# A change to a kernel

A Trainium2 kernel in raw Bass for eight cores. Each change is traced through the code before it is run; then its result is given, and at the end why.

## The inputs

From the reference program:

~~~python
kernel_name = 'mk_audio_tower_d1_tok_audfeat512_r4_67791e'
~~~

The reference program's inputs, by name, type and shape, before any split over the cores:

~~~text
x: float32 [32, 375, 128]
L0_tok_qkv_w: float32 [128, 384]
L0_tok_qkv_b: float32 [384]
L0_tok_out_w: float32 [128, 128]
L0_tok_out_b: float32 [128]
L0_tok_ffn_w1: float32 [128, 512]
L0_tok_ffn_b1: float32 [512]
L0_tok_ffn_w2: float32 [512, 128]
L0_tok_ffn_b2: float32 [128]
L0_tok_n1_g: float32 [128]
L0_tok_n1_b: float32 [128]
L0_tok_n2_g: float32 [128]
L0_tok_n2_b: float32 [128]
L0_tok_conv_w: float32 [128, 128, 3]
L0_tok_conv_b: float32 [128]
L0_tok_cn_g: float32 [128]
L0_tok_cn_b: float32 [128]
L0_attn_Wq: float32 [64, 128]
L0_attn_Wk: float32 [64, 128]
L0_attn_Wv: float32 [128, 128]
L0_attn_log_lambda: float32 [1]
L0_ffn_Wr: float32 [128, 8]
L0_ffn_br: float32 [8]
L0_ffn_W1: float32 [8, 128, 512]
L0_ffn_b1: float32 [8, 512]
L0_ffn_W2: float32 [8, 512, 128]
L0_ffn_b2: float32 [8, 128]
~~~

## The kernel

This version passes the check below. Parts that the changes do not touch are left out, as marked.

~~~python
from contextlib import ExitStack
import concourse.bass as bass
import numpy as np
from concourse import mybir
ALU = mybir.AluOpType
ACT = mybir.ActivationFunctionType
AX = mybir.AxisListType
F32 = mybir.dt.float32
F32R = mybir.dt.float32r
U32 = mybir.dt.uint32
NCORES = 8
BATCHES, N, C = 32, 375, 128
B = BATCHES // NCORES
G = 2
BG = B // G
H, DK = 8, 16
HP = H // 2
TOP = max(1, min(int(N * 0.25), N - 1))
S = 96
NE = N + 1
NT, TP = 3, 125
TILES = H * NT
FF = 512
NF = FF // 128
NP = (N + 1) // 2
PT_, PR = 2, 94
D2 = 64
E = 8
VW = DK + 1
OW = H * (C + DK)
CHOOSE_BANKS = (0, 2)
HIDDEN_BANKS = ((6, 7, 1), (6, 7, 1, 3, 4, 5))
OUTPUT_BANKS = ((0,), (0, 2))
GATE_LOADS = ((0, 1), (1, 4), (4, E))
EPS = 1e-5
BIG = 3.0e38
SELF_SLOT = S - 1
NSEL = 6
RING = 5
CF, CK = 6, 19
K_BM, K_TOK = 0, H * S
K_ROW, K_M = K_TOK + NT + 1, K_TOK + NT + 1 + NE
K_E8, K_END = K_M + 2, K_M + 2 + E
P_ID, P_W, P_BQ, P_END = 0, 128, 128 + 3 * C, 129 + 3 * C
ORDER = (
    "a0 a0 a0 a0 a0 s0 s0 a0 s0 s0 a0 s0 s0 s0 a1 s0 a1 s0 s0 a1 s0 a1 s0 s1 s1 a1 s1 s1 a1 s1 s1 a1 s1 s1 s1 s1 s1 "
    "s1 a2 c0 a2 a2 a2 c0 c0 c0 s2 a2 c0 a2 s2 c0 a2 s2 c0 s2 a3 a3 c0 c0 c0 c0 a3 s2 a3 a3 s2 a3 s2 s2 a3 c0 s2 s2 "
# ... lines 48 to 55 left out
def run_in_order(stages):
    at = {}
    for word in ORDER.split():
        make = stages.get(word[0])
        if make is None:
            continue
        if word not in at:
            at[word] = make(int(word[1:]))
        next(at[word], None)
    for word, steps in at.items():
        for _ in steps:
            raise ValueError(f"ORDER leaves steps of {word}")
def shape_constants():
    k = np.zeros((128, K_END), np.float32)
    p = np.arange(128)
    col = np.arange(H * S)
    k[:, K_BM:K_BM + H * S] = (p[:, None] // DK == col // S) & (col % S < TOP)
    k[:, K_TOK:K_TOK + NT] = p[:, None] + TP * np.arange(NT)[None]
    k[:, K_ROW:K_ROW + NE] = np.arange(NE)[None]
    k[:, K_M] = p == SELF_SLOT
    k[:, K_M + 1] = p != SELF_SLOT
    k[:, K_E8:K_E8 + E] = np.arange(E)[None]
    return k
def stacking():
    channel, row = np.arange(2 * DK)[:, None], np.arange(128)[None]
    same = (channel // DK == row // (4 * DK)) & (channel % DK == row % DK)
    copy = row % (4 * DK) // DK
    blocks = [same & ((copy < 2) == high) for high in (True, False)]
    for h in range(2):
        blocks += [same & (row // (4 * DK) == h) & ((copy % 2 == 0) == high) for high in (True, False)]
    return np.concatenate(blocks, axis=1).astype(np.float32)
def audio_tower(nc, a, out):
    with ExitStack() as ctx:
        def sb(name, shape, dt=F32):
            return ctx.enter_context(nc.sbuf_tensor(name, shape, dt))
        def passing(shapes, dt=F32R):
            with ExitStack() as place_of:
                return [place_of.enter_context(nc.sbuf_tensor(name, shape, *(own or [dt]))) for name, shape, *own in shapes]
        def sem(name):
            return ctx.enter_context(nc.semaphore(name))
        idx_dram = nc.dram_tensor("top_idx_scratch", [B * H, S], F32, kind="Internal").ap()
        max_dram = nc.dram_tensor("top_max_scratch", [B * H, S], F32, kind="Internal").ap()
        gate_dram = nc.dram_tensor("gate_scratch", [G, E, BG * NP], F32, kind="Internal").ap()
        early = sb("early", [128, P_END])
        ident = early[:, P_ID:P_ID + 128]
        wqkv = early[:, P_W:P_W + 3 * C]
        minus_id = sb("minus_id", [128, 128], F32R)
        kc = sb("shape_consts", [128, K_END])
        bqT = early[:, P_BQ:P_BQ + 1]
        bv_bc = sb("bv_bc", [128, C])
# ... lines 106 to 118 left out
        euler = sb("euler", [128, 1])
        wr = sb("wr", [128, E])
        br_bc = sb("br_bc", [128, E])
        sel_f, = passing([("stacking_loaded", [128, HP * NSEL * 128])], F32)
        pick, = passing([("pick", [128, NT, H * S])])
        mw1, = passing([("mw1", [128, E, FF])], F32)
        mw1_lo = sb("mw1_lo", [128, E, FF], F32R)
# ... lines 126 to 135 left out
        rest_of_x = sb("rest_of_x", [128, B * (NT * C + 2 * NE) - E * NF * C])
        xsum = sb("xsum", [128, B])
        xneg = sb("xneg", [128, B])
        parts = passing([(f"{n}_part{u}", [128, NE]) for n in "qk" for u in range(2)])
        parts = {n: parts[2 * k:2 * k + 2] for k, n in enumerate("qk")}
        h2nT = [sb(f"h2nT{g}", [128, BG * NP]) for g in range(G)]
        gateT = [sb(f"gateT{g}", [128, BG * NP])[0:E] for g in range(G)]
        q_stack, k_stack = passing([("q_stack", [128, RING, NE]), ("k_stack", [128, RING, 2, NE])])
        mw1_hi = sb("mw1_hi", [128, E, FF], F32R)
        h2n_hi, h2n_lo = ([sb(f"h2n_{n}0", [128, BG * NP], F32R)] for n in ("hi", "lo"))
        rest_of_stacks = sb("rest_of_stacks", [128, 3 * RING * NE - E * FF - 2 * BG * NP])
        maxes = sb("maxes", [128, B, H * NT])
        mrow, mwork = (sb(f"choose_rows{u}", [BG * H, N])[:] for u in range(2))
        top_v = sb("top_v", [BG * H, S])
# ... lines 150 to 152 left out
        idx_col = sb("idx_col", [S, B * H])
        xmean = sb("xmean", [128, S])
        vmean = [sb(f"vmean{w}", [S, C]) for w in range(2)]
        sel_r, = passing([("stacking", [128, HP, NSEL, 128])])
        qraw, q_hi0, q_hi1, q_lo0, q_lo1, idx_bc, r1, *keys, v0, v1, qsel = passing(
            [("qraw", [128, NT, C], F32)] + [(f"q_{n}{w}", [128, NT, C], F32R) for n in ("hi", "lo") for w in range(2)]
            + [("idx_bc", [128, H * S], F32), ("r1", [128, NT, C], F32)]
            + [(f"kTc{w}{u}", [128, N], F32) for w in range(2) for u in range(2)]
            + [(f"v{w}", [128, NT, H * VW], F32) for w in range(2)] + [("qsel", [128, H * S], F32)])
        q_hi, q_lo, kTc, v = [q_hi0, q_hi1], [q_lo0, q_lo1], [keys[0:2], keys[2:4]], [v0, v1]
# ... lines 163 to 187 left out
        def both(name, shape, dt=F32):
            return [sb(f"{name}{w}", shape, dt) for w in range(2)]
        x1T = both("x1T", [128, N])
        hT = both("hT", [128, NF, N])
        after = [(hT[w][:].rearrange("p f n -> p (f n)"), NT * C, N + 2) for w in range(2)]
# ... lines 193 to 223 left out
        ps = ctx.enter_context(nc.psum_tensor("ps", [128, 8, 512], F32))
        s_x = sem("s_x_loaded")
        s_w0 = sem("s_weights_of_phase_A_loaded")
        s_w = sem("s_weights_loaded")
        s_w1 = sem("s_experts_first_weights_loaded")
        s_set = sem("s_constants_set")
        s_sel = sem("s_stacking_loaded")
        s_sel_ready = sem("s_stacking_rounded")
        s_minus = sem("s_minus_identity")
        s_lam = sem("s_lambda")
        s_lam_done = sem("s_lambda_scales")
        s_e = sem("s_euler")
        s_end = sem("s_zero_columns")
        A = {n: sem("A_" + n) for n in
             "x_turned xT xneg xcT q_proj k_proj q_hi k_hi q_rem k_rem q_lo k_lo q_pair k_pair q_stack k_stack scores maxed".split()}
        T = {n: sem("T_" + n) for n in "turned rows idx_ready idx_turned idx_col stored chain".split()}
        Hd = {n: sem("H_" + n) for n in "k_proj kTc xmean vmean vmean_out q_proj v_proj q_raw q_hi q_lo v_rows xb".split()}
        names = ("idx_loaded nm_loaded pick place gathered qsel "
# ... lines 242 to 246 left out
        W = {n: sem("B_" + n) for n in names}
        M = {n: sem("M_" + n) for n in "w1_hi w1_lo w2_hi w2_lo hidden relu low y weighed summed gates0 gates1 gates2 out_turned out_ready out_stored".split()}
        chain_f = [sem(f"dve_chain_attention{w}") for w in range(2)]
        chain_k = [sem(f"dve_chain_rest{w}") for w in range(2)]
        early_loads = [
            (early[:, 0:P_W], a["early"][:, 0:P_W]), (early[:, P_W:P_END], a["early"][:, P_W:P_END]),
        ]
        loads = [
            (kc[:], a["consts"]),
            (bv_bc[:], a["v_b"].to_broadcast([128, C])), (bo_bc[:], a["out_b"].to_broadcast([128, C])),
            (lam[:, 0:1], a["log_lambda"].to_broadcast([128, 1])),
            (wo[:], a["out_w"]),
# ... lines 259 to 268 left out
        NLOADS = 16 * len(loads)
        NSET = 20
        xd = a["x"].rearrange("b (t p) c -> b p t c", p=TP)
        od = out.rearrange("b (t p) c -> p b t c", p=PR)
        idx_flat = idx_dram.rearrange("(b h) s -> b (h s)", h=H)
        max_flat = max_dram.rearrange("(b h) s -> b (h s)", h=H)
        def score_bank(n):
            return n % 4 if n < TILES * BG else 2 + n % 2
        def rest_banks(i):
            return (2, 3) if i % 2 == 0 else (4, 5)
        block = ctx.enter_context(nc.Block())
        @block.sync
        def _(sp):
            def x_load(b):
                sp.dma_start(x[0:TP, b], xd[b]).then_inc(s_x, 16)
            x_load(0)
            for dst, src in early_loads:
                sp.dma_start(dst, src).then_inc(s_w0, 16)
            sp.wait_ge(s_sel, 1)
            for p in range(HP):
                rows = slice(2 * DK * p, 2 * DK * p + 2 * DK)
                sp.dma_start(sel_f[rows, NSEL * 128 * p:NSEL * 128 * p + NSEL * 128], a["stacking"]).then_inc(s_sel, 16)
            for b in range(1, B):
                sp.wait_ge(s_x, 16 * b)
                x_load(b)
            for dst, src in loads:
                sp.dma_start(dst, src).then_inc(s_w, 16)
            def choose(g):
                for _ in range(S // 8 + 1):
                    yield
                rows = slice(BG * H * g, BG * H * g + BG * H)
                sp.wait_ge(T["idx_ready"], g + 1)
                sp.dma_start(idx_dram[rows], top_if[:]).then_inc(T["stored"], 16)
                sp.dma_start(max_dram[rows], top_r[:]).then_inc(T["stored"], 16)
                yield
            def attention(b):
                sp.wait_ge(T["stored"], 2 * 16 * (b // BG + 1))
                if b:
                    sp.wait_ge(W["pick"], b)
                else:
                    sp.wait_ge(A["k_pair"], HP * B)
                sp.dma_start(idx_bc[0:TP], idx_flat[b:b + 1].to_broadcast([TP, H * S])).then_inc(W["idx_loaded"], 16)
                yield
                if b:
                    sp.wait_ge(W["s2"], 2 * b)
                else:
                    sp.wait_ge(s_set, NSET)
                for half, row in ((0, 64), (1, 0)):
                    sp.dma_start(qsel[row:row + 1, 384 * half:384 * half + 384],
                                 max_flat[b:b + 1, 384 * half:384 * half + 384]).then_inc(W["nm_loaded"], 16)
                yield
                if b == B - 1:
                    sp.wait_ge(W["gathered"], B)
                    sp.dma_start(mw1[:], a["W1"].rearrange("e p f -> p e f")).then_inc(s_w1, 16)
                for _ in range(2, 8):
                    yield
            def load_gates(g):
                sp.wait_ge(W["gate_out"], 16 * BG * (g + 1))
                if g == 0:
                    sp.wait_ge(W["scattered"], B)
                for k, (first, end) in enumerate(GATE_LOADS):
                    if g:
                        sp.wait_ge(M["weighed"], E * (g - 1) + end)
                    sp.dma_start(gate_bc[:, first:end],
                                 gate_dram[g:g + 1, first:end].to_broadcast([128, end - first, BG * NP])
                                 ).then_inc(M[f"gates{k}"], 16)
            def rest(i):
                for _ in range(17):
                    yield
                sp.wait_ge(W["gateT"], i + 1)
                g, w = divmod(i, BG)
                sp.dma_start(gate_dram[g, :, NP * w:NP * w + NP], gateT[g][:, NP * w:NP * w + NP]).then_inc(W["gate_out"], 16)
                if g and w == BG - 1:
                    load_gates(g)
                yield
            def experts(g):
                if g == 0:
                    load_gates(g)
                for _ in range(4 * E + 2):
                    yield
                sp.wait_ge(M["out_ready"], g + 1)
                for w in range(BG):
                    sp.dma_start(od[:, BG * g + w], h2[g][0:PR, w]).then_inc(M["out_stored"], 16)
                yield
            run_in_order({"c": choose, "f": attention, "k": rest, "m": experts})
            sp.wait_ge(M["out_stored"], 16 * B)
        @block.tensor
        def _(pe):
            mm = nc.tensor.matmul
            tr = nc.tensor.transpose
            def project(b):
                if b == 0:
                    pe.wait_ge(s_w0, 16 * len(early_loads))
                pe.wait_ge(s_x, 16 * (b + 1))
                if b:
                    pe.wait_ge(A["k_stack"], HP * b)
                for t in range(NT):
                    last = tr(ps[:, 4, TP * t:TP * t + TP], x[0:TP, b, t, :], ident[0:TP, 0:TP])
                last.then_inc(A["x_turned"], 1)
                yield
                pe.wait_ge(s_end, 1 + B)
                pe.wait_ge(A["xT"], b + 1)
                if b:
                    pe.wait_ge(A["q_lo"], b)
                    pe.wait_ge(A["k_lo"], b)
                mm(ps[:, 5, 0:NE], wqkv[:, 0:C], xT[:, b, :], start=True, stop=True).then_inc(A["q_proj"], 1)
                pe.wait_ge(A["xcT"], b + 1)
                mm(ps[:, 6, 0:NE], wqkv[:, C:2 * C], xcT[b][:], start=True, stop=True).then_inc(A["k_proj"], 1)
                yield
                if b == 0:
                    pe.wait_ge(s_minus, 1)
                for n, bank in (("q", 5), ("k", 6)):
                    pe.wait_ge(A[n + "_hi"], b + 1)
                    mm(ps[:, bank, 0:NE], minus_id[:], parts[n][0][:], start=False, stop=True,
                       skip_group_check=True).then_inc(A[n + "_rem"], 1)
                yield
                if b == 0:
                    pe.wait_ge(s_sel_ready, 1)
                for p in range(HP):
                    for n, banks in (("q", (7,)), ("k", (4, 5))):
                        if HP * b + p:
                            pe.wait_ge(A[n + "_stack"], HP * b + p)
                        pe.wait_ge(A[n + "_lo"], b + 1)
                        for k, bank in enumerate(banks, start=("q", "k").index(n)):
                            for part in range(2):
                                last = mm(ps[:, bank, 0:NE], sel_r[:, p, 2 * k + part, :], parts[n][part][:],
                                          start=(part == 0), stop=(part == 1))
                        last.then_inc(A[n + "_pair"], 1)
                    yield
            def scores(b):
                for i in range(TILES):
                    n = TILES * b + i
                    back = 4 if b < BG else 2
                    if n >= back:
                        pe.wait_ge(A["maxed"], n - back + 1)
                    h, t = divmod(i, NT)
                    pair = HP * b + h // 2
                    pe.wait_ge(A["q_stack"], pair + 1)
                    pe.wait_ge(A["k_stack"], pair + 1)
                    mm(ps[0:TP, score_bank(n), 0:NE], q_stack[:, pair % RING, TP * t:TP * t + TP],
                       k_stack[:, pair % RING, h % 2, :], start=True, stop=True).then_inc(A["scores"], 1)
                    if i % 2:
                        yield
            def choose(g):
                pe.wait_ge(A["maxed"], TILES * BG * (g + 1))
                for t in range(NT):
                    last = tr(ps[0:BG * H, CHOOSE_BANKS[g], TP * t:TP * t + TP],
                              maxes[0:TP, BG * g:BG * g + BG, t:H * NT:NT].rearrange("p b h -> p (b h)"), ident[0:TP, 0:TP])
                last.then_inc(T["turned"], 1)
                for _ in range(S // 8 + 2):
                    yield
            def rows_of_qv(b):
                if b == 0:
                    pe.wait_ge(s_w, NLOADS)
                pe.wait_ge(A["k_stack"], HP * B)
                if b:
                    pe.wait_ge(Hd["q_raw"], b)
                    pe.wait_ge(Hd["q_hi"], b)
                    pe.wait_ge(Hd["v_rows"], b)
                mm(ps[:, 4, 0:N], wqkv[:, C:2 * C], xcT[b][:, 0:N], start=True, stop=True).then_inc(Hd["k_proj"], 1)
                pe.wait_ge(Hd["xmean"], b + 1)
                mm(ps[0:S, 5, 0:C], xmean[:], wqkv[:, 2 * C:3 * C], start=True, stop=True).then_inc(Hd["vmean"], 1)
                yield
                pe.wait_ge(Hd["kTc"], b + 1)
                for t in range(NT):
                    last = mm(ps[0:TP, 4, C * t:C * t + C], xT[:, b, TP * t:TP * t + TP], wqkv[:, 0:C], start=True, stop=True)
                last.then_inc(Hd["q_proj"], 1)
                pe.wait_ge(Hd["vmean_out"], b + 1)
                for t in range(NT):
                    last = mm(ps[0:TP, 5, C * t:C * t + C], xT[:, b, TP * t:TP * t + TP], wqkv[:, 2 * C:3 * C], start=True, stop=True)
                last.then_inc(Hd["v_proj"], 1)
                yield
            def attention(b):
                w = b % 2
                yield
                if b == 0:
                    pe.wait_ge(T["rows"], 1)
                else:
                    pe.wait_ge(W["e2"], 2 * b)
                pe.wait_ge(Hd["q_hi"], b + 1)
                pe.wait_ge(Hd["q_lo"], b + 1)
                pe.wait_ge(W["pick"], b + 1)
                if b % BG == 0:
                    pe.wait_ge(T["idx_ready"], b // BG + 1)
                    tr(ps[0:S, 0, 384:384 + BG * H], top_if[:], ident[0:BG * H, 0:BG * H]).then_inc(T["idx_turned"], 1)
                for half in range(2):
                    for t in range(NT):
# ... lines 456 to 464 left out
                for t in range(NT):
                    for half in range(2):
                        if t:
                            pe.wait_ge(W[f"e{t - 1}"], 2 * b + half + 1)
                        mm(ps[0:TP, half, 0:384], kTc[w][half][:, TP * t:TP * t + TP],
                           qsel[:, 384 * half:384 * half + 384], start=True, stop=True).then_inc(W[f"s{t}"], 1)
                    yield
                pe.wait_ge(W["e2"], 2 * (b + 1))
                pe.wait_ge(Hd["v_rows"], b + 1)
                if b:
                    pe.wait_ge(W["r1"], b)
                else:
                    pe.wait_ge(A["q_stack"], HP * B)
                for h in range(H):
                    for t in range(NT):
                        last = mm(ps[0:S, 7, VW * h:VW * h + VW], ex[0:TP, t, S * h:S * h + S],
# ... lines 481 to 483 left out
                pe.wait_ge(W["on"], b + 1)
                pe.wait_ge(W["place"], b + 1)
                if b == 0:
                    pe.wait_ge(A["k_lo"], B)
                else:
                    pe.wait_ge(W["attnT"], b)
                for h in range(H):
# ... lines 491 to 501 left out
            def rest(i):
                w = i % 2
                X, Y = rest_banks(i)
# ... lines 505 to 507 left out
                elif i == 0:
                    pe.wait_ge(T["rows"], G)
                else:
                    for n in ("q_raw", "q_hi", "v_rows"):
# ... lines 512 to 659 left out
        def _(act):
            fn = nc.scalar.activation
            def table_ahead(k, f):
                fn(unused[:, k:k + 1], mhalf[:, 0:1], f)
            act.wait_ge(s_set, 1)
            table_ahead(1, ACT.Exp)
            def project(b):
                if b == 0:
                    act.wait_ge(s_w0, 16 * len(early_loads))
                act.wait_ge(A["x_turned"], b + 1)
                fn(xT[:, b, 0:N], ps[:, 4, 0:N], ACT.Identity, accum_out=xsum[:, b:b + 1]).then_inc(A["xT"], 1)
                act.wait_ge(A["xT"], b + 1)
                fn(xneg[:, b:b + 1], xsum[:, b:b + 1], ACT.Copy, scale=-1.0 / N).then_inc(A["xneg"], 1)
                act.wait_ge(A["xneg"], b + 1)
                fn(xcT[b][:, 0:N], ps[:, 4, 0:N], ACT.Identity, bias=xneg[:, b:b + 1]).then_inc(A["xcT"], 1)
                yield
                if b:
                    act.wait_ge(A["q_pair"], HP * b)
                    act.wait_ge(A["k_pair"], HP * b)
                act.wait_ge(A["q_proj"], b + 1)
                fn(parts["q"][0][:], ps[:, 5, 0:NE], ACT.Identity, bias=bqT).then_inc(A["q_hi"], 1)
                act.wait_ge(A["k_proj"], b + 1)
                fn(parts["k"][0][:], ps[:, 6, 0:NE], ACT.Copy).then_inc(A["k_hi"], 1)
                yield
                act.wait_ge(A["q_rem"], b + 1)
                fn(parts["q"][1][:], ps[:, 5, 0:NE], ACT.Identity, bias=bqT).then_inc(A["q_lo"], 1)
                act.wait_ge(A["k_rem"], b + 1)
                fn(parts["k"][1][:], ps[:, 6, 0:NE], ACT.Copy).then_inc(A["k_lo"], 1)
                yield
                for pair in range(HP * b, HP * b + HP):
                    if pair >= RING:
                        act.wait_ge(A["scores"], 2 * NT * (pair - RING + 1))
                    act.wait_ge(A["q_pair"], pair + 1)
                    fn(q_stack[:, pair % RING, :], ps[:, 7, 0:NE], ACT.Copy).then_inc(A["q_stack"], 1)
                    act.wait_ge(A["k_pair"], pair + 1)
                    fn(k_stack[:, pair % RING], ps[:, 4:6, 0:NE], ACT.Copy).then_inc(A["k_stack"], 1)
                    yield
            def part_weights(k):
                e = k % E
                if k == 0:
                    act.wait_ge(s_w1, 16)
                    act.wait_ge(A["scores"], TILES * B)
                if k == E:
                    act.wait_ge(W["r1"], B)
                if k < E:
                    fn(mw1_hi[:, e, :], mw1[:, e, :], ACT.Copy).then_inc(M["w1_hi"], 1)
                else:
                    fn(mw2_hi[:, e], mw2[:, e], ACT.Copy).then_inc(M["w2_hi"], 1)
                yield
            def rows_of_qv(b):
                w = b % 2
                if b == 0:
                    act.wait_ge(s_set, NSET)
                if b:
                    act.wait_ge(Hd["vmean"], b)
                fn(xmean[:], mean_w[:], ACT.Copy, scale=xsum[:, b:b + 1]).then_inc(Hd["xmean"], 1)
                if b >= 2:
                    act.wait_ge(W["s2"], 2 * (b - 1))
                act.wait_ge(Hd["k_proj"], b + 1)
                for u in range(2):
                    last = fn(kTc[w][u][64 * u:64 * u + 64], ps[64 * u:64 * u + 64, 4, 0:N], ACT.Copy)
                last.then_inc(Hd["kTc"], 1)
                if b >= 2:
                    act.wait_ge(W["on"], b - 1)
                act.wait_ge(Hd["vmean"], b + 1)
                fn(vmean[w][:], ps[0:S, 5, 0:C], ACT.Copy).then_inc(Hd["vmean_out"], 1)
                yield
                act.wait_ge(Hd["q_proj"], b + 1)
                if b:
                    act.wait_ge(Hd["q_lo"], b)
                fn(qraw[0:TP].rearrange("p t c -> p (t c)"), ps[0:TP, 4, 0:NT * C], ACT.Copy).then_inc(Hd["q_raw"], 1)
                if b >= 2:
                    act.wait_ge(W["gathered"], b - 1)
                fn(q_hi[w][0:TP].rearrange("p t c -> p (t c)"), ps[0:TP, 4, 0:NT * C], ACT.Copy).then_inc(Hd["q_hi"], 1)
                act.wait_ge(Hd["v_proj"], b + 1)
                if b >= 2:
                    act.wait_ge(W["av"], b - 1)
                for t in range(NT):
                    last = fn(v[w][0:TP, t, 0:H * VW].rearrange("p (h c) -> p h c", c=VW)[:, :, 0:DK],
                              ps[0:TP, 5, C * t:C * t + C].rearrange("p (h c) -> p h c", c=DK), ACT.Copy)
                last.then_inc(Hd["v_rows"], 1)
                yield
# ... lines 742 to 759 left out
            def rest(i):
                w = i % 2
                X, Y = rest_banks(i)
# ... lines 763 to 819 left out
            def experts(g):
                halves = (range(NF // 2), range(NF // 2, NF))
                def relu(e, fs):
                    done = E * g + e
                    if fs[0] == 0 and done >= 2:
                        act.wait_ge(M["y"], 2 * (done - 1))
                        act.wait_ge(M["low"], 2 * (done - 1))
                    for f in fs:
                        act.wait_ge(M["hidden"], NF * done + f + 1)
                        bank, bias = ps[:, HIDDEN_BANKS[g][(NF * e + f) % len(HIDDEN_BANKS[g])], 0:BG * NP], mb1[:, NF * e + f:NF * e + f + 1]
                        fn(mh_hi[e % 2][:, f, :], bank, ACT.Relu, bias=bias)
                        fn(mh[e % 2][:, f, :], bank, ACT.Relu, bias=bias).then_inc(M["relu"], 1)
                if g == 0:
                    act.wait_ge(W["xn1"], B)
# ... lines 834 to 845 left out
        def _(pool):
            g_ = nc.gpsimd
            g_.memset(mhalf[:], -0.5).then_inc(s_set, 1)
            g_.memset(xT[:, :, N:NE], 0.0).then_inc(s_end, 1)
            for u in range(B):
                g_.memset(xcT[u][:, N:NE], 0.0).then_inc(s_end, 1)
            g_.memset(mean_w[:], 1.0 / N).then_inc(s_set, 1)
            g_.memset(qsel[:], 0.0).then_inc(s_set, 1)
            g_.memset(ones_f[:], 1.0).then_inc(s_set, 1)
            for w in range(2):
                for u in range(2):
                    g_.memset(kTc[w][u][:], 0.0).then_inc(s_set, 1)
                g_.memset(v[w][:], 0.0).then_inc(s_set, 1)
                g_.memset(cp[w][:], -BIG).then_inc(s_set, 1)
                g_.memset(ka[w][:], 1.0).then_inc(s_set, 1)
            g_.memset(euler[:], float(np.e)).then_inc(s_e, 1)
            pool.wait_ge(s_e, 1)
            pool.wait_ge(s_set, 14)
            for w in range(2):
                g_.memset(kTc[w][0][64:65, :], 1.0).then_inc(s_set, 1)
                g_.memset(kTc[w][1][0:1, :], 1.0).then_inc(s_set, 1)
                pool.wait_ge(s_set, 16 + 3 * w)
                for t in range(NT):
# ... lines 869 to 871 left out
            for u in range(2):
                g_.memset(opad[u][:].bitcast(F32), 0.0).then_inc(s_lam, 1)
            pool.wait_ge(s_w, NLOADS)
            pool.wait_ge(s_e, 1)
            g_.tensor_tensor(lam[:, 1:2], euler[:], lam[:, 0:1], ALU.pow).then_inc(s_lam, 1)
            def root(k, u, b, rows, nt):
                pool.wait_ge(W[f"veps{k}"], b + 1)
                g_.tensor_tensor(rstd[u][0:rows, 0:nt], veps[u][0:rows, 0:nt], mhalf[0:rows, 0:nt], ALU.pow).then_inc(W[f"rstd{k}"], 1)
            def rows_of_qv(b):
                w = b % 2
                pool.wait_ge(A["x_turned"], b + 1)
                g_.tensor_tensor(x[0:TP, b], x[0:TP, b], bo_bc[0:TP, None, :].to_broadcast([TP, NT, C]), ALU.add).then_inc(Hd["xb"], 1)
                yield
                pool.wait_ge(Hd["q_raw"], b + 1)
                pool.wait_ge(Hd["q_hi"], b + 1)
                g_.tensor_tensor(q_lo[w][0:TP].rearrange("p t c -> p (t c)"), qraw[0:TP].rearrange("p t c -> p (t c)"),
                                 q_hi[w][0:TP].bitcast(F32).rearrange("p t c -> p (t c)"), ALU.subtract).then_inc(Hd["q_lo"], 1)
                yield
# ... lines 890 to 927 left out
            def part_weights(k):
                e = k % E
                if k < E:
                    pool.wait_ge(M["w1_hi"], e + 1)
                    g_.tensor_tensor(mw1_lo[:, e, :], mw1[:, e, :], mw1_hi[:, e, :].bitcast(F32), ALU.subtract).then_inc(M["w1_lo"], 1)
                else:
                    pool.wait_ge(M["w2_hi"], e + 1)
                    g_.tensor_tensor(mw2_lo[:, e], mw2[:, e], mw2_hi[:, e].bitcast(F32), ALU.subtract).then_inc(M["w2_lo"], 1)
                yield
            def experts(g):
                def low(e, half):
                    done, fs = E * g + e, slice(NF // 2 * half, NF // 2 * half + NF // 2)
                    if half == 0 and done >= 2:
                        pool.wait_ge(M["y"], 2 * (done - 1))
                    pool.wait_ge(M["relu"], NF * done + NF // 2 * (half + 1))
                    g_.tensor_tensor(mh_lo[e % 2][:, fs, :], mh[e % 2][:, fs, :], mh_hi[e % 2][:, fs, :].bitcast(F32),
                                     ALU.subtract).then_inc(M["low"], 1)
# ... lines 945 to 956 left out
        def _(dve):
            vv = nc.vector
            cnt = [0]
            vv.memset(sel_f[:], 0.0).then_inc(s_sel, 1)
            dve.wait_ge(s_w0, 16 * len(early_loads))
            vv.tensor_scalar(minus_id[:], ident, -1.0, None, ALU.mult).then_inc(s_minus, 1)
            dve.wait_ge(s_sel, 1 + 16 * HP)
            vv.tensor_copy(sel_r[:].rearrange("p a b c -> p (a b c)"), sel_f[:]).then_inc(s_sel_ready, 1)
            def single(ins):
                cnt[0] += 1
                ins.then_inc(T["chain"], 1)
                dve.wait_ge(T["chain"], cnt[0])
            def scores(b):
                for i in range(TILES):
                    n = TILES * b + i
                    dve.wait_ge(A["scores"], n + 1)
                    vv.tensor_reduce(maxes[0:TP, b, i:i + 1], ps[0:TP, score_bank(n), 0:N], AX.X, ALU.max).then_inc(A["maxed"], 1)
                    if i % 2:
                        yield
            def choose(g):
                dve.wait_ge(T["turned"], g + 1)
                vv.tensor_copy(mrow, ps[0:BG * H, CHOOSE_BANKS[g], 0:N]).then_inc(T["rows"], 1)
                dve.wait_ge(T["rows"], g + 1)
                yield
                src = mrow
                for r in range(S // 8):
                    t8 = top_v[:, 8 * r:8 * r + 8]
                    single(vv.max(t8, src))
                    dst = mwork if src is mrow else mrow
                    last = vv.max_index(top_i[:, 8 * r:8 * r + 8], t8, src)
                    if r < S // 8 - 1:
                        last = vv.match_replace(dst, t8, src, -BIG)
                        src = dst
                    single(last)
                    yield
                if g:
                    dve.wait_ge(T["stored"], 2 * 16 * g)
                    dve.wait_ge(T["idx_turned"], g)
                single(vv.tensor_copy(top_if[:], top_i[:]))
                vv.memset(top_if[:, TOP:S], -1.0)
                single(vv.memset(top_v[:, TOP:S], 0.0))
                vv.tensor_scalar(top_r[:], top_v[:], -1.0, None, ALU.mult).then_inc(T["idx_ready"], 1)
                if g:
                    yield
                    return
                dve.wait_ge(s_lam, 3)
                single(vv.tensor_scalar(lam[:, 1:2], lam[:, 1:2], 0.001, None, ALU.max))
                single(vv.tensor_tensor(lam[:, 2:3], lam[:, 1:2], lam[:, 1:2], ALU.mult))
                single(vv.tensor_scalar(lam[:, 1:2], lam[:, 2:3], 2.0, None, ALU.mult))
                single(vv.reciprocal(lam[:, 2:3], lam[:, 1:2]))
                vv.tensor_scalar(lam[:, 3:4], lam[:, 2:3], -1.0, None, ALU.mult).then_inc(s_lam_done, 1)
                yield
            def chained(at, sem_):
                k = [0]
                def link(ins):
                    k[0] += 1
                    ins.then_inc(sem_, 1)
                    dve.wait_ge(sem_, at + k[0])
                return link, k
            def moments(b, link, u, src, rows, nt, n):
                for t in range(nt):
                    last = vv.bn_stats(st[u][0:rows, t, :], src(t))
                link(last)
                for t in range(nt):
                    last = vv.bn_aggr(mv[u][0:rows, t, :], st[u][0:rows, t, :])
                last.then_inc(W[f"aggr{n}"], 1)
                dve.wait_ge(W[f"aggr{n}"], b + 1)
                vv.tensor_scalar(veps[u][0:rows, 0:nt], mv[u][0:rows, 0:nt, 1], EPS, None, ALU.add).then_inc(W[f"veps{n}"], 1)
            def norm(b, link, u, src, dst, rows, nt, n):
                moments(b, link, u, src, rows, nt, n)
                dve.wait_ge(W[f"rstd{n}"], b + 1)
                for t in range(nt):
                    last = vv.tensor_scalar(dst(t), src(t), mv[u][0:rows, t, 0:1], rstd[u][0:rows, t:t + 1],
                                            ALU.subtract, ALU.mult)
                return last
# ... lines 1032 to 1090 left out
            def rest(i):
                w = i % 2
                u = 1 + w
                X, Y = rest_banks(i)
# ... lines 1095 to 1202 left out
def kernel(**inputs):
# ... lines 1204 to 1208 left out
    tok = {k[4:]: v for k, v in w.items() if k.startswith("tok_")}
    att = {k[5:]: v for k, v in w.items() if k.startswith("attn_")}
    moe = {k[4:]: v for k, v in w.items() if k.startswith("ffn_")}
    laid = {
        "early": _np.concatenate([_np.eye(128, dtype=_np.float32), tok["qkv_w"], tok["qkv_b"][:C, None]], axis=1),
        "stacking": stacking(),
        "consts": shape_constants(),
        "v_b": tok["qkv_b"][2 * C:].reshape(1, C),
        "out_w": tok["out_w"],
# ... lines 1218 to 1240 left out
    for name, value in (("x", x[:B]), *laid.items()):
        aps[name] = nc.dram_tensor(f"in_{name}", value.shape, _mybir.dt.from_np(value.dtype), kind="ExternalInput").ap()
    out = nc.dram_tensor("out_0", (B, NP, C), _mybir.dt.float32, kind="ExternalOutput").ap()
# ... lines 1244 to 1249 left out
~~~

## The check

Each version is built for the chip and then run in the instruction-level simulator with its race detector on. The run must end, and the outputs must be finite and agree with the reference within bounds. A version can fail by a data race, a semaphore race, a deadlock, NaN or inf, wrong values, a read of memory that it has not written, or a refusal by the build. The simulator fills memory that was never written with NaN and refuses most reads of bytes that still belong to an earlier tile.

## Change 1, to the kernel above

~~~diff
--- before.py
+++ after.py
@@ -14,12 +14,13 @@
 G = 2
 BG = B // G
 H, DK = 8, 16
-HP = H // 2
+QG, QH = 2, 4
 TOP = max(1, min(int(N * 0.25), N - 1))
 S = 96
 NE = N + 1
 NT, TP = 3, 125
 TILES = H * NT
+PAIRS = TILES // 2
 FF = 512
 NF = FF // 128
 NP = (N + 1) // 2
@@ -35,13 +36,11 @@
 EPS = 1e-5
 BIG = 3.0e38
 SELF_SLOT = S - 1
-NSEL = 6
-RING = 5
 CF, CK = 6, 19
 K_BM, K_TOK = 0, H * S
 K_ROW, K_M = K_TOK + NT + 1, K_TOK + NT + 1 + NE
 K_E8, K_END = K_M + 2, K_M + 2 + E
-P_ID, P_W, P_BQ, P_END = 0, 128, 128 + 3 * C, 129 + 3 * C
+P_ID, P_WQ, P_WK, P_BQ, P_B4, P_END = 0, 128, 128 + QG * 128, 128 + 2 * QG * 128, 129 + 2 * QG * 128, 129 + 2 * QG * 128 + QG
 ORDER = (
     "a0 a0 a0 a0 a0 s0 s0 a0 s0 s0 a0 s0 s0 s0 a1 s0 a1 s0 s0 a1 s0 a1 s0 s1 s1 a1 s1 s1 a1 s1 s1 a1 s1 s1 s1 s1 s1 "
     "s1 a2 c0 a2 a2 a2 c0 c0 c0 s2 a2 c0 a2 s2 c0 a2 s2 c0 s2 a3 a3 c0 c0 c0 c0 a3 s2 a3 a3 s2 a3 s2 s2 a3 c0 s2 s2 "
@@ -76,14 +75,10 @@
     k[:, K_M + 1] = p != SELF_SLOT
     k[:, K_E8:K_E8 + E] = np.arange(E)[None]
     return k
-def stacking():
-    channel, row = np.arange(2 * DK)[:, None], np.arange(128)[None]
-    same = (channel // DK == row // (4 * DK)) & (channel % DK == row % DK)
-    copy = row % (4 * DK) // DK
-    blocks = [same & ((copy < 2) == high) for high in (True, False)]
-    for h in range(2):
-        blocks += [same & (row // (4 * DK) == h) & ((copy % 2 == 0) == high) for high in (True, False)]
-    return np.concatenate(blocks, axis=1).astype(np.float32)
+def quad_columns(w):
+    out = np.zeros((*w.shape[:-1], QG, QH, 32), np.float32)
+    out[..., :DK] = w.reshape(*w.shape[:-1], QG, QH, DK)
+    return out.reshape(*w.shape[:-1], QG * 128)
 def audio_tower(nc, a, out):
     with ExitStack() as ctx:
         def sb(name, shape, dt=F32):
@@ -98,8 +93,7 @@
         gate_dram = nc.dram_tensor("gate_scratch", [G, E, BG * NP], F32, kind="Internal").ap()
         early = sb("early", [128, P_END])
         ident = early[:, P_ID:P_ID + 128]
-        wqkv = early[:, P_W:P_W + 3 * C]
-        minus_id = sb("minus_id", [128, 128], F32R)
+        wqkv = sb("wqkv", [128, 3 * C])
         kc = sb("shape_consts", [128, K_END])
         bqT = early[:, P_BQ:P_BQ + 1]
         bv_bc = sb("bv_bc", [128, C])
@@ -119,7 +113,6 @@
         euler = sb("euler", [128, 1])
         wr = sb("wr", [128, E])
         br_bc = sb("br_bc", [128, E])
-        sel_f, = passing([("stacking_loaded", [128, HP * NSEL * 128])], F32)
         pick, = passing([("pick", [128, NT, H * S])])
         mw1, = passing([("mw1", [128, E, FF])], F32)
         mw1_lo = sb("mw1_lo", [128, E, FF], F32R)
@@ -136,14 +129,12 @@
         rest_of_x = sb("rest_of_x", [128, B * (NT * C + 2 * NE) - E * NF * C])
         xsum = sb("xsum", [128, B])
         xneg = sb("xneg", [128, B])
-        parts = passing([(f"{n}_part{u}", [128, NE]) for n in "qk" for u in range(2)])
-        parts = {n: parts[2 * k:2 * k + 2] for k, n in enumerate("qk")}
         h2nT = [sb(f"h2nT{g}", [128, BG * NP]) for g in range(G)]
         gateT = [sb(f"gateT{g}", [128, BG * NP])[0:E] for g in range(G)]
-        q_stack, k_stack = passing([("q_stack", [128, RING, NE]), ("k_stack", [128, RING, 2, NE])])
+        q4, k4 = passing([("q_quads", [128, B, QG, NE]), ("k_quads", [128, B, QG, NE])], F32)
         mw1_hi = sb("mw1_hi", [128, E, FF], F32R)
         h2n_hi, h2n_lo = ([sb(f"h2n_{n}0", [128, BG * NP], F32R)] for n in ("hi", "lo"))
-        rest_of_stacks = sb("rest_of_stacks", [128, 3 * RING * NE - E * FF - 2 * BG * NP])
+        rest_of_stacks = sb("rest_of_stacks", [128, 2 * B * QG * NE - E * FF - 2 * BG * NP])
         maxes = sb("maxes", [128, B, H * NT])
         mrow, mwork = (sb(f"choose_rows{u}", [BG * H, N])[:] for u in range(2))
         top_v = sb("top_v", [BG * H, S])
@@ -153,7 +144,6 @@
         idx_col = sb("idx_col", [S, B * H])
         xmean = sb("xmean", [128, S])
         vmean = [sb(f"vmean{w}", [S, C]) for w in range(2)]
-        sel_r, = passing([("stacking", [128, HP, NSEL, 128])])
         qraw, q_hi0, q_hi1, q_lo0, q_lo1, idx_bc, r1, *keys, v0, v1, qsel = passing(
             [("qraw", [128, NT, C], F32)] + [(f"q_{n}{w}", [128, NT, C], F32R) for n in ("hi", "lo") for w in range(2)]
             + [("idx_bc", [128, H * S], F32), ("r1", [128, NT, C], F32)]
@@ -227,15 +217,11 @@
         s_w = sem("s_weights_loaded")
         s_w1 = sem("s_experts_first_weights_loaded")
         s_set = sem("s_constants_set")
-        s_sel = sem("s_stacking_loaded")
-        s_sel_ready = sem("s_stacking_rounded")
-        s_minus = sem("s_minus_identity")
         s_lam = sem("s_lambda")
         s_lam_done = sem("s_lambda_scales")
         s_e = sem("s_euler")
-        s_end = sem("s_zero_columns")
         A = {n: sem("A_" + n) for n in
-             "x_turned xT xneg xcT q_proj k_proj q_hi k_hi q_rem k_rem q_lo k_lo q_pair k_pair q_stack k_stack scores maxed".split()}
+             "x_turned xT xneg xcT q_proj k_proj q_quads k_quads scores maxed".split()}
         T = {n: sem("T_" + n) for n in "turned rows idx_ready idx_turned idx_col stored chain".split()}
         Hd = {n: sem("H_" + n) for n in "k_proj kTc xmean vmean vmean_out q_proj v_proj q_raw q_hi q_lo v_rows xb".split()}
         names = ("idx_loaded nm_loaded pick place gathered qsel "
@@ -249,10 +235,10 @@
         chain_f = [sem(f"dve_chain_attention{w}") for w in range(2)]
         chain_k = [sem(f"dve_chain_rest{w}") for w in range(2)]
         early_loads = [
-            (early[:, 0:P_W], a["early"][:, 0:P_W]), (early[:, P_W:P_END], a["early"][:, P_W:P_END]),
+            (early[:, 0:P_WQ], a["early"][:, 0:P_WQ]), (early[:, P_WQ:P_END], a["early"][:, P_WQ:P_END]),
         ]
         loads = [
-            (kc[:], a["consts"]),
+            (kc[:], a["consts"]), (wqkv[:], a["qkv_w"]),
             (bv_bc[:], a["v_b"].to_broadcast([128, C])), (bo_bc[:], a["out_b"].to_broadcast([128, C])),
             (lam[:, 0:1], a["log_lambda"].to_broadcast([128, 1])),
             (wo[:], a["out_w"]),
@@ -272,8 +258,6 @@
         od = out.rearrange("b (t p) c -> p b t c", p=PR)
         idx_flat = idx_dram.rearrange("(b h) s -> b (h s)", h=H)
         max_flat = max_dram.rearrange("(b h) s -> b (h s)", h=H)
-        def score_bank(n):
-            return n % 4 if n < TILES * BG else 2 + n % 2
         def rest_banks(i):
             return (2, 3) if i % 2 == 0 else (4, 5)
         block = ctx.enter_context(nc.Block())
@@ -284,10 +268,6 @@
             x_load(0)
             for dst, src in early_loads:
                 sp.dma_start(dst, src).then_inc(s_w0, 16)
-            sp.wait_ge(s_sel, 1)
-            for p in range(HP):
-                rows = slice(2 * DK * p, 2 * DK * p + 2 * DK)
-                sp.dma_start(sel_f[rows, NSEL * 128 * p:NSEL * 128 * p + NSEL * 128], a["stacking"]).then_inc(s_sel, 16)
             for b in range(1, B):
                 sp.wait_ge(s_x, 16 * b)
                 x_load(b)
@@ -306,7 +286,7 @@
                 if b:
                     sp.wait_ge(W["pick"], b)
                 else:
-                    sp.wait_ge(A["k_pair"], HP * B)
+                    sp.wait_ge(A["k_proj"], B)
                 sp.dma_start(idx_bc[0:TP], idx_flat[b:b + 1].to_broadcast([TP, H * S])).then_inc(W["idx_loaded"], 16)
                 yield
                 if b:
@@ -361,56 +341,49 @@
                     pe.wait_ge(s_w0, 16 * len(early_loads))
                 pe.wait_ge(s_x, 16 * (b + 1))
                 if b:
-                    pe.wait_ge(A["k_stack"], HP * b)
+                    pe.wait_ge(A["k_quads"], b)
                 for t in range(NT):
                     last = tr(ps[:, 4, TP * t:TP * t + TP], x[0:TP, b, t, :], ident[0:TP, 0:TP])
                 last.then_inc(A["x_turned"], 1)
                 yield
-                pe.wait_ge(s_end, 1 + B)
                 pe.wait_ge(A["xT"], b + 1)
                 if b:
-                    pe.wait_ge(A["q_lo"], b)
-                    pe.wait_ge(A["k_lo"], b)
-                mm(ps[:, 5, 0:NE], wqkv[:, 0:C], xT[:, b, :], start=True, stop=True).then_inc(A["q_proj"], 1)
+                    pe.wait_ge(A["q_quads"], b)
+                for g, bank in ((0, 5), (1, 6)):
+                    last = mm(ps[:, bank, 0:N], early[:, P_WQ + 128 * g:P_WQ + 128 * g + 128], xT[:, b, 0:N], start=True, stop=True)
+                last.then_inc(A["q_proj"], 1)
+                yield
                 pe.wait_ge(A["xcT"], b + 1)
-                mm(ps[:, 6, 0:NE], wqkv[:, C:2 * C], xcT[b][:], start=True, stop=True).then_inc(A["k_proj"], 1)
-                yield
-                if b == 0:
-                    pe.wait_ge(s_minus, 1)
-                for n, bank in (("q", 5), ("k", 6)):
-                    pe.wait_ge(A[n + "_hi"], b + 1)
-                    mm(ps[:, bank, 0:NE], minus_id[:], parts[n][0][:], start=False, stop=True,
-                       skip_group_check=True).then_inc(A[n + "_rem"], 1)
-                yield
-                if b == 0:
-                    pe.wait_ge(s_sel_ready, 1)
-                for p in range(HP):
-                    for n, banks in (("q", (7,)), ("k", (4, 5))):
-                        if HP * b + p:
-                            pe.wait_ge(A[n + "_stack"], HP * b + p)
-                        pe.wait_ge(A[n + "_lo"], b + 1)
-                        for k, bank in enumerate(banks, start=("q", "k").index(n)):
-                            for part in range(2):
-                                last = mm(ps[:, bank, 0:NE], sel_r[:, p, 2 * k + part, :], parts[n][part][:],
-                                          start=(part == 0), stop=(part == 1))
-                        last.then_inc(A[n + "_pair"], 1)
-                    yield
+                for g, bank in ((0, 7), (1, 4)):
+                    last = mm(ps[:, bank, 0:N], early[:, P_WK + 128 * g:P_WK + 128 * g + 128], xcT[b][:, 0:N], start=True, stop=True)
+                last.then_inc(A["k_proj"], 1)
+                yield
             def scores(b):
-                for i in range(TILES):
-                    n = TILES * b + i
-                    back = 4 if b < BG else 2
-                    if n >= back:
-                        pe.wait_ge(A["maxed"], n - back + 1)
-                    h, t = divmod(i, NT)
-                    pair = HP * b + h // 2
-                    pe.wait_ge(A["q_stack"], pair + 1)
-                    pe.wait_ge(A["k_stack"], pair + 1)
-                    mm(ps[0:TP, score_bank(n), 0:NE], q_stack[:, pair % RING, TP * t:TP * t + TP],
-                       k_stack[:, pair % RING, h % 2, :], start=True, stop=True).then_inc(A["scores"], 1)
-                    if i % 2:
-                        yield
+                pe.wait_ge(A["q_quads"], b + 1)
+                pe.wait_ge(A["k_quads"], b + 1)
+                if b >= BG:
+                    for i in range(TILES):
+                        pe.wait_ge(A["maxed"], PAIRS * BG + max(TILES * (b - BG) + i - 1, 0))
+                        g, t, j = i // (QH * NT), i // QH % NT, i % QH
+                        rows = slice(32 * j, 32 * j + DK)
+                        mm(ps[0:TP, 2 + i % 2, 0:N], q4[rows, b, g, TP * t:TP * t + TP], k4[rows, b, g, 0:N],
+                           start=True, stop=True).then_inc(A["scores"], 1)
+                        if i % 2:
+                            yield
+                    return
+                for g in range(QG):
+                    for t in range(NT):
+                        for half in range(2):
+                            n = PAIRS * b + 2 * (NT * g + t) + half
+                            if n >= 2:
+                                pe.wait_ge(A["maxed"], n - 1)
+                            for j in (2 * half, 2 * half + 1):
+                                rows = slice(32 * j, 32 * j + DK)
+                                last = mm(ps[0:TP, j, 0:N], q4[rows, b, g, TP * t:TP * t + TP], k4[rows, b, g, 0:N], start=True, stop=True)
+                            last.then_inc(A["scores"], 1)
+                            yield
             def choose(g):
-                pe.wait_ge(A["maxed"], TILES * BG * (g + 1))
+                pe.wait_ge(A["maxed"], (PAIRS + TILES * g) * BG)
                 for t in range(NT):
                     last = tr(ps[0:BG * H, CHOOSE_BANKS[g], TP * t:TP * t + TP],
                               maxes[0:TP, BG * g:BG * g + BG, t:H * NT:NT].rearrange("p b h -> p (b h)"), ident[0:TP, 0:TP])
@@ -420,7 +393,7 @@
             def rows_of_qv(b):
                 if b == 0:
                     pe.wait_ge(s_w, NLOADS)
-                pe.wait_ge(A["k_stack"], HP * B)
+                pe.wait_ge(A["k_quads"], B)
                 if b:
                     pe.wait_ge(Hd["q_raw"], b)
                     pe.wait_ge(Hd["q_hi"], b)
@@ -474,7 +447,7 @@
                 if b:
                     pe.wait_ge(W["r1"], b)
                 else:
-                    pe.wait_ge(A["q_stack"], HP * B)
+                    pe.wait_ge(A["k_quads"], B)
                 for h in range(H):
                     for t in range(NT):
                         last = mm(ps[0:S, 7, VW * h:VW * h + VW], ex[0:TP, t, S * h:S * h + S],
@@ -484,7 +457,7 @@
                 pe.wait_ge(W["on"], b + 1)
                 pe.wait_ge(W["place"], b + 1)
                 if b == 0:
-                    pe.wait_ge(A["k_lo"], B)
+                    pe.wait_ge(A["q_quads"], B)
                 else:
                     pe.wait_ge(W["attnT"], b)
                 for h in range(H):
@@ -673,32 +646,21 @@
                 act.wait_ge(A["xneg"], b + 1)
                 fn(xcT[b][:, 0:N], ps[:, 4, 0:N], ACT.Identity, bias=xneg[:, b:b + 1]).then_inc(A["xcT"], 1)
                 yield
-                if b:
-                    act.wait_ge(A["q_pair"], HP * b)
-                    act.wait_ge(A["k_pair"], HP * b)
                 act.wait_ge(A["q_proj"], b + 1)
-                fn(parts["q"][0][:], ps[:, 5, 0:NE], ACT.Identity, bias=bqT).then_inc(A["q_hi"], 1)
+                for g, bank in ((0, 5), (1, 6)):
+                    last = fn(q4[:, b, g, 0:N], ps[:, bank, 0:N], ACT.Identity, bias=early[:, P_B4 + g:P_B4 + g + 1])
+                last.then_inc(A["q_quads"], 1)
+                yield
                 act.wait_ge(A["k_proj"], b + 1)
-                fn(parts["k"][0][:], ps[:, 6, 0:NE], ACT.Copy).then_inc(A["k_hi"], 1)
-                yield
-                act.wait_ge(A["q_rem"], b + 1)
-                fn(parts["q"][1][:], ps[:, 5, 0:NE], ACT.Identity, bias=bqT).then_inc(A["q_lo"], 1)
-                act.wait_ge(A["k_rem"], b + 1)
-                fn(parts["k"][1][:], ps[:, 6, 0:NE], ACT.Copy).then_inc(A["k_lo"], 1)
-                yield
-                for pair in range(HP * b, HP * b + HP):
-                    if pair >= RING:
-                        act.wait_ge(A["scores"], 2 * NT * (pair - RING + 1))
-                    act.wait_ge(A["q_pair"], pair + 1)
-                    fn(q_stack[:, pair % RING, :], ps[:, 7, 0:NE], ACT.Copy).then_inc(A["q_stack"], 1)
-                    act.wait_ge(A["k_pair"], pair + 1)
-                    fn(k_stack[:, pair % RING], ps[:, 4:6, 0:NE], ACT.Copy).then_inc(A["k_stack"], 1)
-                    yield
+                for g, bank in ((0, 7), (1, 4)):
+                    last = fn(k4[:, b, g, 0:N], ps[:, bank, 0:N], ACT.Copy)
+                last.then_inc(A["k_quads"], 1)
+                yield
             def part_weights(k):
                 e = k % E
                 if k == 0:
                     act.wait_ge(s_w1, 16)
-                    act.wait_ge(A["scores"], TILES * B)
+                    act.wait_ge(A["scores"], (PAIRS + TILES) * BG)
                 if k == E:
                     act.wait_ge(W["r1"], B)
                 if k < E:
@@ -846,9 +808,6 @@
         def _(pool):
             g_ = nc.gpsimd
             g_.memset(mhalf[:], -0.5).then_inc(s_set, 1)
-            g_.memset(xT[:, :, N:NE], 0.0).then_inc(s_end, 1)
-            for u in range(B):
-                g_.memset(xcT[u][:, N:NE], 0.0).then_inc(s_end, 1)
             g_.memset(mean_w[:], 1.0 / N).then_inc(s_set, 1)
             g_.memset(qsel[:], 0.0).then_inc(s_set, 1)
             g_.memset(ones_f[:], 1.0).then_inc(s_set, 1)
@@ -957,22 +916,28 @@
         def _(dve):
             vv = nc.vector
             cnt = [0]
-            vv.memset(sel_f[:], 0.0).then_inc(s_sel, 1)
-            dve.wait_ge(s_w0, 16 * len(early_loads))
-            vv.tensor_scalar(minus_id[:], ident, -1.0, None, ALU.mult).then_inc(s_minus, 1)
-            dve.wait_ge(s_sel, 1 + 16 * HP)
-            vv.tensor_copy(sel_r[:].rearrange("p a b c -> p (a b c)"), sel_f[:]).then_inc(s_sel_ready, 1)
             def single(ins):
                 cnt[0] += 1
                 ins.then_inc(T["chain"], 1)
                 dve.wait_ge(T["chain"], cnt[0])
             def scores(b):
-                for i in range(TILES):
-                    n = TILES * b + i
+                if b >= BG:
+                    for i in range(TILES):
+                        h, t = QH * (i // (QH * NT)) + i % QH, i // QH % NT
+                        dve.wait_ge(A["scores"], PAIRS * BG + TILES * (b - BG) + i + 1)
+                        vv.tensor_reduce(maxes[0:TP, b, NT * h + t:NT * h + t + 1], ps[0:TP, 2 + i % 2, 0:N], AX.X,
+                                         ALU.max).then_inc(A["maxed"], 1)
+                        if i % 2:
+                            yield
+                    return
+                for i in range(PAIRS):
+                    n = PAIRS * b + i
+                    g, t, half = i // (2 * NT), i // 2 % NT, i % 2
+                    h = QH * g + 2 * half
                     dve.wait_ge(A["scores"], n + 1)
-                    vv.tensor_reduce(maxes[0:TP, b, i:i + 1], ps[0:TP, score_bank(n), 0:N], AX.X, ALU.max).then_inc(A["maxed"], 1)
-                    if i % 2:
-                        yield
+                    vv.tensor_reduce(maxes[0:TP, b, NT * h + t:NT * (h + 2):NT], ps[0:TP, 2 * half:2 * half + 2, 0:N], AX.X,
+                                     ALU.max).then_inc(A["maxed"], 1)
+                    yield
             def choose(g):
                 dve.wait_ge(T["turned"], g + 1)
                 vv.tensor_copy(mrow, ps[0:BG * H, CHOOSE_BANKS[g], 0:N]).then_inc(T["rows"], 1)
@@ -1210,8 +1175,9 @@
     att = {k[5:]: v for k, v in w.items() if k.startswith("attn_")}
     moe = {k[4:]: v for k, v in w.items() if k.startswith("ffn_")}
     laid = {
-        "early": _np.concatenate([_np.eye(128, dtype=_np.float32), tok["qkv_w"], tok["qkv_b"][:C, None]], axis=1),
-        "stacking": stacking(),
+        "early": _np.concatenate([_np.eye(128, dtype=_np.float32), quad_columns(tok["qkv_w"][:, :C]), quad_columns(tok["qkv_w"][:, C:2 * C]),
+                                  tok["qkv_b"][:C, None], quad_columns(tok["qkv_b"][:C]).reshape(QG, 128).T], axis=1),
+        "qkv_w": tok["qkv_w"],
         "consts": shape_constants(),
         "v_b": tok["qkv_b"][2 * C:].reshape(1, C),
         "out_w": tok["out_w"],
~~~

### Trace

**Step 1, the hunks in order.**
- Constants: `HP`, `NSEL` and `RING` go. `QG, QH = 2, 4` and `PAIRS = 12` come in. New `early` column offsets are P_WQ 128, P_WK 384, P_BQ 640, P_B4 641, P_END 643.
- Host: `stacking()` becomes `quad_columns`.
- SBUF: `wqkv` becomes its own tensor. `minus_id`, `sel_f`, `parts` and `sel_r` go. `q4`, `k4` replace the stacks, and `rest_of_stacks` is resized.
- Semaphores: `s_sel`, `s_sel_ready`, `s_minus`, `s_end` and the hi/lo/rem/pair/stack entries go. `q_quads` and `k_quads` come in.
- SP: `early_loads` is split at P_WQ, `loads` gains `qkv_w`, the stacking loads go, and `attention(0)` waits on `k_proj`.
- PE: `project` uses banks 4 to 7, `scores` banks 0 to 3 and then 2 and 3. The waits in `choose`, `rows_of_qv` and `attention` change.
- ACT: `project` writes `q4` and `k4`; `part_weights` has a new count.
- Pool: the zero-column memsets go. DVE: the preamble goes and `scores` is rewritten. `kernel`: `early` and `qkv_w` are laid out anew.

**Step 2, host layout.** The columns of `early` are 128 + 256 + 256 + 1 + 2 = 643 = P_END. `quad_columns` puts head 4g+j at column 128g+32j with 16 live and 16 zero columns. The bias, `.reshape(QG, 128).T`, is [128, 2], and column P_B4+g matches the rows of quad g. K keeps no bias, as in the removed `ACT.Copy`. Operand widths agree.

**Step 3, overlaid space.** `q4` and `k4` are each 4·2·376·4 = 12032 B, together 24064. The tensors laid over them are `mw1_hi` 16384, two `h2n` at 1504 each, and `rest_of_stacks` (6016−4096−752)·4 = 4672. The sum is 24064, so nothing later slides under `k4`. `sel_f` shared bytes with `pick`, `mw1` and the permanent `mw1_lo`; its removal shifts nothing. `parts` shared with `h2nT` and `gateT`, four times 1504 B, which remain. Growth is +1504 (stacks), +520 (`early`), +1536 (`wqkv`) and −512 (`minus_id`), about 3 KB. The full total cannot be formed because allocations are left out; a small risk of no space remains.

**Step 4, does anything write over live `q4`/`k4`?** `mw1_hi` is written after `act.wait_ge(A["scores"], (PAIRS + TILES) * BG)` = 72. Increments are 12 for each of b=0,1 and 24 for each of b=2,3, giving 72 exactly. That is the last score matmul, and the Trainium skill (TensorE page) states that matmuls start and end in program order. The `h2n` writes are in left-out lines; `rest(0)` on PE visibly waits `T["rows"] >= G`, which lies behind every maximum.

**Step 5, `project` banks.** b=0: transposes fill bank 4, ACT reads it into `xT` and `xcT`. Q goes to banks 5 and 6 after `xT >= 1`. K goes to 7 and 4 after `xcT >= 1`, so both ACT reads of bank 4 are over. b=1: bank 4 is rewritten after `k_quads >= 1`, which is incremented by the bank-4 copy, the last of the trip; the same wait covers bank 7. Banks 5 and 6 wait `q_quads >= 1`. b=3 repeats this with 3. Does ACT read early? It waits for `q_proj` and `k_proj`, each attached to the second of two ordered matmuls. The bias bytes sit behind `s_w0 >= 32`. ACT is strict FIFO, so an increment on the second copy covers the first. Each bank has one owner at a time.

**Step 6, scores for b=0,1.** n=0 writes banks 0,1 and n=1 writes 2,3 with no wait. n=2 waits `maxed >= 1`, which is the reduce of n=0. b=1 begins at n=12 with `maxed >= 11`, the reduce of n=10, on banks 0,1. The last is n=23 with `maxed >= 22`. Matmuls of different row tiles may overlap; could two hit one bank? j=0..3 go to banks 0..3, and a bank is reused only after its reduce, so row tiles never meet in a bank. DVE never reads the half being written.

**Step 7, scores for b=2,3.** b=2, i=0 and i=1 both wait 24, i.e. all earlier reduces. i=2 waits 25, the reduce of i=0 in bank 2. i=23 waits 46, covering i=21. b=3, i=0 waits 24+23=47, covering b=2's i=22 in bank 2; i=1 waits 48 for i=23 in bank 3. i=23 waits 70. Every reuse is ordered, again across row tiles.

**Step 8, operand legality.** Stationary rows are 32j to 32j+16, start 0/32/64/96, for both operands; these are the starts that skill page names. The output is 125 partitions by 375 fp32, within one bank. The odd 375 is used with plain F32 operands. The DVE reduce takes [125, 2, 375] from PSUM as its only tensor input; the advanced-details page allows one instruction several banks. Whether the builder asks more at partition 96, the Trainium skill does not say.

**Step 9, where maxima land.** The slice `NT*h+t : NT*(h+2) : NT` for h=0, t=2 gives 2, 5. For h=6, t=2 it gives 20, 23. That is two elements each time, for heads h and h+1, the heads of banks 2·half and 2·half+1. For b≥2, i=13 gives g=1, t=0, j=1 on PE and h=5, t=0 on DVE. All 24 columns are filled. `choose(0)` waits 24 and `choose(1)` waits (12+24)·2 = 72, matching the totals.

**Step 10, does the step order still work?** `project` now yields 3 times on PE and ACT against seven `a` words; spent generators return None and nothing is left over. `scores` yields 12 times on both PE and DVE, as before. ACT's ring wait on `scores` is gone, and no wait in `project` names a DVE increment. In each `s` word DVE's reduce follows only the matmul of the same word, and PE looks back to earlier words. No cycle forms.

**Step 11, removed waits.** `s_end` guarded column N of `xT` and `xcT`; the changed reads stop at `0:N`, and `q4` is read to 375. The visible `rows_of_qv` reads also stop there. `wqkv` is first read after `s_w >= NLOADS`, and `NLOADS` follows `len(loads)`. `idx_bc` used to lie at bytes 7680 to 10752 of the region shared with `sel_r`; that reader is gone, so the `k_proj` wait need protect nothing. `rows_of_qv(0)` reuses banks 4 and 5 after `k_quads >= 4`, behind ACT's earlier `q4` copies in FIFO order. Attention's bank 7 waits the same. The next wait, `q_quads >= 4`, frees bank 6; its matmuls are left out. Banks 0,1 follow `T["rows"] >= 1`. DVE lost its direct `s_w0` wait, but its first read follows PE, which holds one.

**Step 12, numbers.** The hi/lo reconstruction is replaced by plain fp32 products of 16 terms, so selection should not lose accuracy.

**Step 13, weighing.** No fault was found. The riskiest new access is row tiles sharing score banks 2 and 3 in batches 2 and 3, closed by the `i - 1` count for later batches. Remaining doubt lies in the unseen space total, the builder's rule at partition 96 and left-out lines. The forecast is that the version should pass.

Verdict before the run: it passes the check (chance of passing: 87 in 100).

### Result

The version passed the check.

## Why change 1 passed

A near version failed with a data race:

~~~text
PsumBankConflict: PSUM bank conflict (core 0): PE WRITE(ps) and the earlier DVE READ(ps) both use PSUM bank 0, partitions 0-31, and nothing orders them: the earlier instruction is DVE instruction #25 and engine PE is only synchronized with DVE instructions through #24.
Prior Instruction I-2448 : DVE TensorCopy wait:S[T_turned]>=1 out=[dt.float32@choose_rows0_set:[[375, 16], [1, 375]]] in=[dt.float32@ps_set:[[4096, 16], [1, 375]]]  update:S[T_rows]++1
[cut]
~~~

From that version to this one:

~~~diff
--- before.py
+++ after.py
@@ -362,4 +362,14 @@
                 pe.wait_ge(A["q_quads"], b + 1)
                 pe.wait_ge(A["k_quads"], b + 1)
+                if b >= BG:
+                    for i in range(TILES):
+                        pe.wait_ge(A["maxed"], PAIRS * BG + max(TILES * (b - BG) + i - 1, 0))
+                        g, t, j = i // (QH * NT), i // QH % NT, i % QH
+                        rows = slice(32 * j, 32 * j + DK)
+                        mm(ps[0:TP, 2 + i % 2, 0:N], q4[rows, b, g, TP * t:TP * t + TP], k4[rows, b, g, 0:N],
+                           start=True, stop=True).then_inc(A["scores"], 1)
+                        if i % 2:
+                            yield
+                    return
                 for g in range(QG):
                     for t in range(NT):
@@ -374,5 +384,5 @@
                             yield
             def choose(g):
-                pe.wait_ge(A["maxed"], PAIRS * BG * (g + 1))
+                pe.wait_ge(A["maxed"], (PAIRS + TILES * g) * BG)
                 for t in range(NT):
                     last = tr(ps[0:BG * H, CHOOSE_BANKS[g], TP * t:TP * t + TP],
@@ -651,5 +661,5 @@
                 if k == 0:
                     act.wait_ge(s_w1, 16)
-                    act.wait_ge(A["scores"], PAIRS * B)
+                    act.wait_ge(A["scores"], (PAIRS + TILES) * BG)
                 if k == E:
                     act.wait_ge(W["r1"], B)
@@ -912,4 +922,13 @@
                 dve.wait_ge(T["chain"], cnt[0])
             def scores(b):
+                if b >= BG:
+                    for i in range(TILES):
+                        h, t = QH * (i // (QH * NT)) + i % QH, i // QH % NT
+                        dve.wait_ge(A["scores"], PAIRS * BG + TILES * (b - BG) + i + 1)
+                        vv.tensor_reduce(maxes[0:TP, b, NT * h + t:NT * h + t + 1], ps[0:TP, 2 + i % 2, 0:N], AX.X,
+                                         ALU.max).then_inc(A["maxed"], 1)
+                        if i % 2:
+                            yield
+                    return
                 for i in range(PAIRS):
                     n = PAIRS * b + i
~~~

The place most easily broken is PSUM bank 0 between the first choice and the later scores. `CHOOSE_BANKS = (0, 2)` makes `choose(0)` transpose into bank 0, and DVE copies it out with `vv.tensor_copy(mrow, ...)`, which increments `T["rows"]`. `ORDER` then lets PE run `scores(2)` while that choice is under way, and `scores` never waits on `T["rows"]`. The line that keeps it right is the bank index `2 + i % 2` in the `if b >= BG:` branch, matched on DVE: later scores stay in banks 2 and 3.

The near version lacked that branch, so batch 2 wrote `ps[0:TP, j, 0:N]` with j = 0, bank 0. DVE instruction #25 is the `T_rows` copy. The 24 reduces of batches 0 and 1 come before it, and PE's `maxed` waits reached only #24. The unordered write is likely the n = 24 matmul, whose own wait is `maxed` >= 23; the message does not name it.

The deciding rule is in the PSUM page and the message: two engines on one bank and quadrant need an order, whatever the address. For `choose(1)` in bank 2, the wait (12+24)·2 = 72 covers every score reduce.

On a chip. No chip run of this version is shown, and a pass in the simulator leaves that open.

The trace in hindsight. The forecast was right. Step 7 decided it: it placed batches 2 and 3 in banks 2 and 3 and recounted their waits (24, 25, 46, 47, 48, 70 all hold). The gap is that steps 6, 7 and 9 weigh score banks only against score reduces; none sets the `choose(0)` copy of bank 0 against `scores(2)`, the fault of the near version. Step 13 names row tiles as the riskiest access instead. The pass settles the open doubts about the space total and the builder's view of partition 96. Steps 4 and 11 leaned on left-out lines for `h2n` and bank 6.

To carry over. When score tiles are regrouped over more PSUM banks, list every other reader of those banks that runs interleaved, such as the copy in `choose(0)`, and check that the writer's wait counts reach past that reader and not only past the reduces.
